# A change to a kernel

A Trainium2 kernel in raw Bass. Each change is traced through the code before it is run; then its result is given, and at the end why.

## The kernel

This version passes the check below. Parts that the changes do not touch are left out, as marked.

~~~python
from contextlib import ExitStack
import concourse.bass as bass
from concourse import mybir
ALU = mybir.AluOpType
ACT = mybir.ActivationFunctionType
AX_X = mybir.AxisListType.X
F32 = mybir.dt.float32
F32R = mybir.dt.float32r
F16 = mybir.dt.float16
P = 128
HEAD = 64
MIN_TILES = 5
EPS = 1e-5
MASKED = -1e30
DMA = 16
PARTS_OUT = 8
def wait(eng, sem, value):
    if isinstance(value, int) and value <= 0:
        return
    eng.wait_ge(sem, value)
# ... lines 21 to 28 left out
def split_lo_dve(nc, lo, src, hi, scale=None):
    if scale is None:
        return nc.vector.tensor_tensor(lo, src, f32(hi), ALU.subtract)
    return nc.vector.scalar_tensor_tensor(out=lo, in0=src, scalar=scale, in1=f32(hi),
                                          op0=ALU.mult, op1=ALU.subtract)
def three_pass(pe, out, pairs, skip=False):
# ... lines 35 to 39 left out
def layer_kernel(nc, x, ctx_t, wq, wk, wv, wo, bo, sq, sk, sv, so, router, w_gate, w_up, w_down, out):
    NTOK, D = x.shape
    TILES = NTOK // P
    DC = D // P
    _, C, TJ = ctx_t.shape
    J = TJ // 2
# ... lines 46 to 48 left out
    GROUPS = TILES // 2
    STEPS = TILES * PAIRS
    EXPERTS, _, F = w_gate.shape
    FC = F // P
    HALF = 512
    SCALE = HEAD ** -0.5
    assert REM == HEAD and DC == 2 and PAIRS == 8 and HALF == 2 * J and E == 2 * HALF
    with ExitStack() as root:
        def sem(name):
            return root.enter_context(nc.semaphore(name))
        def sbuf(stack, name, shape, dt=F32):
            return stack.enter_context(nc.sbuf_tensor(name, shape, dt))
        def psum(stack, name, shape=(P, HALF)):
            return stack.enter_context(nc.psum_tensor(name, list(shape), F32))
        ident = sbuf(root, "ident", [P, P])
        neg_half = sbuf(root, "neg_half", [P, 2])
        zero = sbuf(root, "zero", [P, 1])
        class Weights:
# ... lines 67 to 73 left out
            def split_hi(self, act, n):
                dmas, stage, hi, lo = self.jobs[n]
                act.wait_ge(self.loaded[n], DMA * len(dmas))
                split_hi_act(nc, hi, stage).then_inc(self.his, 1)
            def split_lo(self, dve, n):
                dmas, stage, hi, lo = self.jobs[n]
                dve.wait_ge(self.his, n + 1)
                split_lo_dve(nc, lo, stage, hi).then_inc(self.los, 1)
            def wait_split(self, eng, jobs):
                eng.wait_ge(self.los, jobs)
        def plain_jobs(w, hi, lo, stages):
            w = w.rearrange("(c p) n -> p c n", p=P)
            half = w.shape[1] // 2
# ... lines 87 to 90 left out
        def ln_buffers(stack, phase, rows, own=True):
            return dict(
                rows=rows,
# ... lines 94 to 102 left out
        def ln_stats(dve, ln, g):
            wait(dve, ln["s_xn"], 2 * g)
            for u in range(2):
                nc.vector.bn_stats(ln["stats"][:, u, :], ln["rows"](g, u)).then_inc(ln["s_stats"], 1)
# ... lines 107 to 112 left out
            nc.vector.tensor_scalar(ln["veps"][:], ln["mv"][:, :, 1], EPS, None, ALU.add).then_inc(ln["s_veps"], 1)
# ... lines 114 to 120 left out
                nc.vector.tensor_scalar(dst, ln["rows"](g, u), ln["mv"][:, u, 0:1],
                                        ln["rstd"][:, u:u + 1], ALU.subtract, ALU.mult).then_inc(ln["s_xn"], 1)
        MAX_TILES = 2 * TILES + 1 + (EXPERTS - 2) * MIN_TILES
        ROW = D + EXPERTS + 1
        CAP = NTOK + P
        acc = nc.dram_tensor("acc", (NTOK + P, D), F32, kind="Internal").ap()
        xs_dram = nc.dram_tensor("xs", (EXPERTS * CAP + MAX_TILES * P, ROW), F32, kind="Internal").ap()
# ... lines 128 to 137 left out
        def make_consts(pool):
            nc.gpsimd.memset(ident[:], 0.0).then_inc(s_const, 1)
            nc.gpsimd.memset(neg_half[:], -0.5).then_inc(s_const, 1)
            nc.gpsimd.memset(zero[:], 0.0).then_inc(s_const, 1)
            pool.wait_ge(s_const, 3)
            nc.gpsimd.affine_select(out=ident[:], in_=ident[:], compare_op=ALU.not_equal, fill=1.0, base=0,
                                    pattern=[[-1, P]], channel_multiplier=1).then_inc(s_const, 1)
            pool.wait_ge(s_const, CONSTS)
        with ExitStack() as ph:
            SLOTS = 3
# ... lines 148 to 197 left out
            s_raw = [sem(f"x_ctx_loaded{i}") for i in range(2)]
# ... lines 199 to 230 left out
            def absorption(t, u, p, first, look, drain, late):
# ... lines 232 to 236 left out
                if u == 0 and not drain and late and p < PAIRS - 1:
# ... lines 238 to 248 left out
            def _(sp):
                def load(t, u):
                    wait(sp, s_ctx, 3 * (t - 1))
                    wait(sp, s_rem, t - 1)
                    sp.dma_start(ctx_raw[:, u, 0, :], ctx_t[t, 0:P, :]).then_inc(s_raw[u], DMA)
                    sp.dma_start(ctx_raw[0:REM, u, 1, :], ctx_t[t, P:C, :]).then_inc(s_raw[u], DMA)
                    sp.dma_start(ctx_raw[REM:P, u, 1, :], ctx_t[t, P:C, :]).then_inc(s_raw[u], DMA)
                def load_x(g):
                    wait(sp, s_kept, DMA * (g - SLOTS + 1))
                    sp.dma_start(x_ring[:, g % SLOTS, :, :], x_dram[:, bass.ds(2 * g, 2), :]).then_inc(s_more, DMA)
                def keep_x(g):
                    sp.wait_ge(bo_added, 2 * g + 2)
                    sp.dma_start(x_mid_rows[:, bass.ds(2 * g, 2), :], x_ring[:, g % SLOTS, :, :]).then_inc(s_kept, DMA)
                sp.dma_start(x_ring[:, 0], x_dram[:, 0:2, :]).then_inc(s_x, DMA)
                sp.dma_start(wk_stage[0], wk[0:P, :].rearrange("p (k j) -> p k j", k=2)).then_inc(s_wk, DMA)
                for rows in (slice(0, REM), slice(REM, P)):
                    sp.dma_start(wk_stage[1][rows], wk[P:C, :].rearrange("p (k j) -> p k j", k=2)).then_inc(s_wk, DMA)
# ... lines 266 to 276 left out
                sp.dma_start(blank_dram, pt_sb[:, 4, 0:ROW]).then_inc(s_blank, DMA)
# ... lines 278 to 283 left out
                sp.dma_start(acc[NTOK:NTOK + P, :], blank_dram[:, 0:D]).then_inc(s_fill, DMA)
# ... lines 285 to 293 left out
                sp.wait_ge(s_kept, DMA * GROUPS)
            @block.gpsimd
            def _(pool):
                make_consts(pool)
                nc.gpsimd.memset(pt_sb[:, 4, 0:ROW - 1], 0.0).then_inc(s_blank_row, 1)
                nc.gpsimd.iota(pt_sb[:, 4, ROW - 1:ROW], pattern=[[0, 1]], base=NTOK, channel_multiplier=1,
                               allow_small_or_imprecise_dtypes=True).then_inc(s_blank_row, 1)
                def split_part(t, u, part):
                    raw = ctx_raw[:, u]
                    if part == 0:
                        pool.wait_ge(s_raw[u], 3 * DMA * (t // 2 + 1))
                        wait(pool, v_mm, PAIRS * (t - 1))
                        wait(pool, s_mm, PAIRS * (t - 1))
                        round_pool(nc, cx_hi[:, u, :], raw[:, 0, :], zero).then_inc(s_ctx, 1)
                    if part == 1:
                        round_pool(nc, cr_hi[:, u, :], raw[:, 1, :], zero).then_inc(s_ctx, 1)
# ... lines 310 to 313 left out
                def tile(t, u, first, last, look, drain=False):
                    for p in range(PAIRS):
# ... lines 316 to 328 left out
                        if p == 6 and not first:
# ... lines 330 to 332 left out
                            row = x_ring[:, (t - 1) // 2 % SLOTS, 1 - u, :]
                            nc.gpsimd.tensor_tensor(row, row, bo_b[:], ALU.add).then_inc(bo_added, 1)
# ... lines 335 to 351 left out
            def _(pe):
# ... lines 353 to 375 left out
                def values(n, u, p):
                    jt, half = p % 4, p // 4
                    wait(pe, v_done, n)
                    rows = slice(jt * P, (jt + 1) * P)
                    c = slice(half * HALF, (half + 1) * HALF)
                    three_pass(pe, v_ps[:], hi_lo(cx_hi[:, u, rows], cx_lo[:, u, rows], wv_hi[:, c], wv_lo[:, c]) + [
                        (cr_hi[:, u, rows], wv_rem[:, c]), (cr_lo[:, u, rows], wv_rem[:, c])]).then_inc(v_mm, 1)
# ... lines 383 to 406 left out
                def tile(t, u, first, last, look, drain=False):
                    for p in range(PAIRS):
# ... lines 409 to 411 left out
                        early, late = [absorption(t, u, p, first, look, drain, k) for k in (False, True)]
# ... lines 413 to 498 left out
            def _(act):
# ... lines 500 to 522 left out
                def tile(t, u, first, last, look, drain=False):
                    for p in range(PAIRS):
# ... lines 525 to 527 left out
                        early, late = [absorption(t, u, p, first, look, drain, k) for k in (False, True)]
# ... lines 529 to 538 left out
                        if (not first if p < LAG_S else cur):
# ... lines 540 to 544 left out
                            for b in range(2):
                                ex = nc.scalar.activation(p_sb[:, k, b * J:(b + 1) * J], s_ps[1 - w][:, b * J:(b + 1) * J],
                                                          ACT.Exp, bias=nmax[:, k, b:b + 1], scale=1.0,
                                                          accum_out=rsum[:, k, b:b + 1])
                            ex.then_inc(exp_done, 1)
# ... lines 550 to 573 left out
            def _(dve):
# ... lines 575 to 581 left out
                def absorbed_lo(m, pair, h, two_banks, mid=False):
# ... lines 583 to 586 left out
                    split_lo_dve(nc, rest, four(bank[REM:P, 2 * P:4 * P]), rest).then_inc(qk_done, 1)
# ... lines 588 to 591 left out
                def wk_lo_copy(pair):
                    dve.wait_ge(wk_hi_done, pair + 1)
                    split_lo_dve(nc, wkt_part(wkt_lo, pair), wk_bank(pair)[:], wkt_part(wkt_hi, pair)).then_inc(wk_done, 1)
                def tile(t, u, first, last, look, drain=False):
                    for p in range(PAIRS):
# ... lines 597 to 599 left out
                        early, late = [absorption(t, u, p, first, look, drain, k) for k in (False, True)]
# ... lines 601 to 631 left out
                        if p % 4 == 3 and (not first if p < LAG_PV else cur):
                            dve.wait_ge(ot_hi_done, 2 * t + (1 if p >= LAG_PV else 0))
                            split_lo_dve(nc, ot_part(ot_lo, p), o_ps[:], ot_part(ot_hi, p)).then_inc(ot_done, 1)
                        if p == 5 and not first:
                            dve.wait_ge(y_mm, t)
                            row = x_ring[:, (t - 1) // 2 % SLOTS, 1 - u, :]
                            nc.vector.tensor_tensor(row, y_ps[:, 0:D], row, ALU.add).then_inc(y_added, 1)
# ... lines 639 to 649 left out
                def rem_lo(t, u):
                    dve.wait_ge(s_ctx, 3 * t + 2)
                    split_lo_dve(nc, cr_lo[:, u, :], ctx_raw[:, u, 1, :], cr_hi[:, u, :]).then_inc(s_rem, 1)
                def split_wv_rem():
                    dve.wait_ge(weights.his, V_SPLIT)
                    split_lo_dve(nc, wv_rem[REM:P, :], p_flat[REM:P, E:2 * E], wv_rem[REM:P, :]).then_inc(weights.los, 1)
# ... lines 656 to 667 left out
        x_sb = sbuf(root, "x_sb", [P, TILES, D])
        mask = sbuf(root, "mask", [P, 4, P])
# ... lines 670 to 672 left out
        s_acc_stored, s_scat = sem("f_acc_stored"), sem("f_rows_scattered")
        r_raw = sbuf(root, "r_raw", [P, DC, EXPERTS])
        s_router = sem("router_loaded")
        I32 = mybir.dt.int32
        first_tile = sbuf(root, "first_tile", [P, EXPERTS + 1], I32)
        last_tile = sbuf(root, "last_tile", [P, EXPERTS], I32)
        region = sbuf(root, "region_shift", [P, EXPERTS], I32)
        pairs = sbuf(root, "pairs", [P, 1], I32)
        last_pair = sbuf(root, "last_pair", [P, 1], I32)
        part_done = sbuf(root, "part_done", [P, PARTS_OUT], I32)
        raw = sbuf(root, "e_raw", [P, 3 * DC * F])
        s_raw = [sem(f"e_raw_loaded{i}") for i in range(3)]
        w_hi = sbuf(root, "e_w_hi", [P, 2, 3 * DC * F], F32R)
        w_lo = sbuf(root, "e_w_lo", [P, 2, 3 * DC * F], F32R)
# ... lines 687 to 692 stand in the diff
                eng.dma_start(raw[:, c * GU:(c + 1) * GU].rearrange("p (c f) -> p c f", c=DC),
                              (w_gate, w_up)[c][e].rearrange("(c p) f -> p c f", p=P)).then_inc(s_raw[c], DMA)
            else:
                eng.dma_start(raw[:, 2 * GU:].rearrange("p (c d) -> p c d", c=FC),
                              w_down[e].rearrange("(c p) d -> p c d", p=P)).then_inc(s_raw[c], DMA)
        with ExitStack() as ph:
            wq_hi, wq_lo = w_hi[:, 0, 0:DC * E], w_lo[:, 0, 0:DC * E]
            wk_hi, wk_lo = w_hi[:, 1, 0:DC * E], w_lo[:, 1, 0:DC * E]
            wv_hi, wv_lo = pair_of(ph, "sv", DC * E)
            wo_hi, wo_lo = pair_of(ph, "so", PAIRS * D)
            xt_hi, xt_lo = [a[:, 1, DC * E:DC * E + 4 * DC * P].rearrange("p (x d t) -> p x d t", x=2, d=DC) for a in (w_hi, w_lo)]
# ... lines 704 to 727 left out
            qk_ps = [psum(ph, f"sqk_ps{i}") for i in range(2)]
            v_ps = psum(ph, "sv_ps")
            s_ps = [psum(ph, f"ss_ps{i}") for i in range(2)]
            t_ps = psum(ph, "st_ps")
            o_ps = psum(ph, "so_ps")
            y_ps = psum(ph, "sy_ps")
            s_zero = sem("s_kbd_zeroed")
            qk_mm, qk_hi_done, qk_done = sem("s_qk_mm"), sem("s_qk_hi"), sem("s_qk_split")
            v_mm, v_done = sem("s_v_mm"), sem("s_v_copied")
            xt_mm, xt_hi_done, xt_done = sem("s_xt_mm"), sem("s_xt_hi"), sem("s_xt_split")
            s_mm, sm_done, max_done, exp_done = sem("s_s_mm"), sem("s_masked"), sem("s_max"), sem("s_exp")
            rinv_done, norm_done = sem("s_rinv"), sem("s_norm")
            t_mm, t_done = sem("s_t_mm"), sem("s_t_copied")
# ... lines 741 to 747 stand in the diff
            base = sbuf(ph, "r_base", [P, EXPERTS])
            hist = sbuf(ph, "r_hist", [P, GROUPS + 1])
            rank = sbuf(ph, "r_rank", [P, 4, EXPERTS])
            minus2 = sbuf(ph, "r_minus2", [P, 2, EXPERTS])
            minus1 = sbuf(ph, "r_minus1", [P, 2, 1])
# ... lines 753 to 762 left out
            gates = [sbuf(ph, f"r_gate{i}", [P, 2, 1]) for i in range(3)]
# ... lines 764 to 766 left out
            hs8, hs4, hs2, hs1 = [sbuf(ph, f"r_hs{w}", [P, 2, 2, w]) for w in (8, 4, 2, 1)]
            slot = sbuf(ph, "r_slot", [P, 2, 2, 1], mybir.dt.uint32)
            r_gate, r_gate2 = sbuf(ph, "r_dma_gate", [P, 1]), sbuf(ph, "r_copy_gate", [P, 1])
            late = {n: dict(
                zip(("lg", "e", "tq", "w2"), [sbuf(ph, f"late{n}_{i}", [P, n, EXPERTS]) for i in range(4)]),
# ... lines 772 to 778 stand in the diff
            upto = sbuf(ph, "tiles_upto", [P, EXPERTS + 1])
# ... lines 780 to 785 stand in the diff
            s_rp, pre_mm, s_place, s_base = sem("r_pool_ops"), sem("r_pre_mm"), sem("r_place_done"), sem("r_base_done")
            s_rgate, chain, s_lexp = sem("r_dma_gate_done"), sem("r_late_chain"), sem("r_late_exp")
# ... lines 788 to 794 stand in the diff
                for g in range(4):
                    group(g, g % 2, first=(g == 0), look=True, look2=True)
                with eng.Fori(2, GROUPS // 2 - 1) as i:
                    for x in range(2):
                        group(2 * i + x, x, first=False, look=True, look2=True)
                for x in range(2):
                    group(GROUPS - 2 + x, x, first=False, look=(x == 0))
                group(GROUPS, 0, first=False, look=False, drain=True)
            block = ph.enter_context(nc.Block())
            @block.sync
            def _(sp):
# ... lines 806 to 810 left out
                for c in range(3):
                    load_piece(sp, 0, c)
                for e in range(EXPERTS):
                    first = e * (TILES + 1)
                    sp.dma_start(xs_tiles[first:first + MIN_TILES],
                                 blank_dram.unsqueeze(0).to_broadcast([MIN_TILES, P, ROW])).then_inc(s_fill, DMA)
                acc_rows = acc[0:NTOK, :].rearrange("(t p) d -> p t d", p=P)
                with sp.Fori(0, GROUPS) as g:
                    sp.wait_ge(y_added, g + 1)
                    sp.dma_start(acc_rows[:, bass.ds(2 * g, 2), :], x_sb[:, bass.ds(2 * g, 2), :]).then_inc(s_acc_stored, DMA)
            @block.gpsimd
            def _(pool):
                nc.gpsimd.memset(f32(kbd_hi[:]), 0.0).then_inc(s_zero, 1)
                nc.gpsimd.memset(f32(kbd_lo[:]), 0.0).then_inc(s_zero, 1)
                G = nc.gpsimd
# ... lines 826 to 850 left out
                def slots_of(g):
# ... lines 852 to 856 left out
                    wait(pool, s_scat, 4 * DMA * g)
# ... lines 858 to 871 left out
                def dma_gate(i):
                    wait(pool, s_rgate, i)
                    nc.gpsimd.tensor_tensor(r_gate[:], zero[:], zero[:], ALU.add).then_inc(s_rgate, 1)
                def scatter(index, row):
                    nc.gpsimd.indirect_dma_start(
                        out=xs_dram, out_offset=bass.IndirectOffsetOnAxis(ap=index, axis=0), in_=row,
                        in_offset=None).then_inc(s_scat, DMA)
# ... lines 879 to 903 left out
                def group(g, x, first, look, look2=False, drain=False):
                    for p in range(PAIRS):
# ... lines 906 to 913 left out
                        if p == 7 and not first:
                            wait(pool, s_xf, 2 * g - 2)
                            ln_rstd(pool, ln_f, g - 1)
                            if not drain:
                                pool.wait_ge(ln_f["s_rstd"], g)
                                G.tensor_tensor(shift_f[:], ln_f["mv"][:, :, 0], ln_f["rstd"][:], ALU.mult).then_inc(s_shift, 1)
                                pool.wait_ge(s_shift, 2 * g - 1)
                                G.tensor_tensor(shift_f[:], zero[:].to_broadcast([P, 2]), shift_f[:], ALU.subtract).then_inc(s_shift, 1)
# ... lines 922 to 925 left out
                nc.gpsimd.affine_select(out=mask[:], in_=mask[:], compare_op=ALU.is_ge, fill=MASKED, base=0,
                                        pattern=[[0, 4], [-1, P]], channel_multiplier=1).then_inc(s_mask, 1)
# ... lines 928 to 932 left out
                for e in range(EXPERTS):
                    G.memset(rank[:, :, e:e + 1], float(EXPERTS - e)).then_inc(s_rc, 1)
                    G.memset(base0[:, e:e + 1], float(e * CAP)).then_inc(s_rc, 1)
                for a, v in ((minus2, -2.0), (minus1, -1.0), (c512, 512.0), (onesf, 1.0)) + tuple((a, 1.0) for a in run):
                    G.memset(a[:], v).then_inc(s_rc, 1)
                for s, t in ((0, -4), (1, -2), (2, 2 * GROUPS - 4), (3, 2 * GROUPS - 2)):
                    for u in range(2):
                        G.iota(rows[:, s, u, ROW - 1:ROW], pattern=[[0, 1]], base=(t + u) * P, channel_multiplier=1,
                               allow_small_or_imprecise_dtypes=True).then_inc(s_rc, 1)
                G.memset(blank_sb[:, 0:ROW - 1], 0.0).then_inc(s_rc, 1)
# ... lines 943 to 948 stand in the diff
                G.memset(ones[:], 1.0).then_inc(s_rc, 1)
                pool.wait_ge(s_rc, R_CONSTS - 2)
                G.tensor_tensor(base[:], base0[:], zero[:].to_broadcast([P, EXPERTS]), ALU.add).then_inc(s_rc, 1)
                G.affine_select(out=before[:], in_=ones[:], compare_op=ALU.is_gt, fill=0.0, base=0,
# ... lines 953 to 971 stand in the diff
                    pe.wait_ge(ln["s_xn"], 2 * g + 2)
                    wait(pe, v_done, 4 * g - 2)
                    for d in range(DC):
                        for u in range(2):
                            mm = pe.transpose(v_ps[:, (2 * d + u) * P:(2 * d + u + 1) * P],
                                              ln["xn"][:, u, d * P:(d + 1) * P], ident[:])
                    mm.then_inc(xt_mm, 1)
                def group(g, x, first, look, look2=False, drain=False):
                    for p in range(PAIRS):
                        n = PAIRS * g + p
                        cur, w = not drain, p % 2
                        if cur:
# ... lines 984 to 988 left out
                            for i, (hi, lo) in enumerate(((wq_hi, wq_lo), (wk_hi, wk_lo))):
                                mm = three_pass(pe, qk_ps[w][:, i * 2 * P:(i + 1) * 2 * P], [
                                    o for d in range(DC) for o in hi_lo(
# ... lines 992 to 994 left out
                        if (not first if p < LAG_S else cur):
                            wait(pe, qk_done, n)
                            wait(pe, sm_done, n - 2)
                            for u in range(2):
                                keys = lambda kbd: kbd[:, 1 - w, u, :, :].rearrange("p h j -> p (h j)")
                                rows = slice(u * P, (u + 1) * P)
# ... lines 1001 to 1028 left out
                        if cur and w == 0:
                            half, u = p // 4, p // 2 % 2
                            rows = slice(u * P, (u + 1) * P)
# ... lines 1032 to 1042 left out
                            three_pass(pe, v_ps[:], [
                                o for d in range(DC) for o in hi_lo(
                                    xt_hi[:, x, d, rows], xt_lo[:, x, d, rows],
                                    wv_hi[:, d * E + half * HALF:d * E + (half + 1) * HALF],
                                    wv_lo[:, d * E + half * HALF:d * E + (half + 1) * HALF])]).then_inc(v_mm, 1)
# ... lines 1048 to 1094 left out
                def prefix(bank, c0, of, n):
                    pe.wait_ge(s_rc, R_CONSTS)
# ... lines 1097 to 1108 left out
                pe.wait_ge(qk_done, PAIRS * GROUPS)
                prefix(qk_ps[1], 0, late[4]["both"], 4)
                pe.wait_ge(sm_done, PAIRS * GROUPS - 1)
# ... lines 1112 to 1118 left out
            def _(act):
# ... lines 1120 to 1123 left out
                def group(g, x, first, look, look2=False, drain=False):
                    for p in range(PAIRS):
# ... lines 1126 to 1134 left out
                        if (not first if p < LAG_EXP else cur):
# ... lines 1136 to 1140 left out
                            for k in range(4):
                                ex = nc.scalar.activation(p_sb[:, s, k * P:(k + 1) * P], sm_sb[:, w, k * P:(k + 1) * P],
                                                          ACT.Exp, bias=nmax[:, s, k:k + 1], scale=1.0,
                                                          accum_out=rsum[:, s, k:k + 1])
                            ex.then_inc(exp_done, 1)
# ... lines 1146 to 1164 left out
                        if p == 1 and cur and not (early and g < 3):
                            act.wait_ge(s_lmax, g - 2)
                            for u in range(2):
                                ex = nc.scalar.activation(e_sb[:, u, :], v_ps[:, u * EXPERTS:(u + 1) * EXPERTS], ACT.Exp,
                                                          bias=lmax[:, u:u + 1], scale=1.0, accum_out=esum[:, u:u + 1])
                            ex.then_inc(s_e, 1)
# ... lines 1171 to 1173 left out
                        if p == 6 and cur and not (early and g < 2):
                            if not early or g >= 4:
                                act.wait_ge(s_scat, 4 * DMA * (g - 3))
# ... lines 1177 to 1185 left out
                        if drain and p == 5:
                            for c in range(3):
                                act.wait_ge(s_raw[c], DMA)
                                cut = slice(c * DC * F, (c + 1) * DC * F)
                                split_hi_act(nc, w_hi[:, 0, cut], raw[:, cut]).then_inc(s_whi, 1)
# ... lines 1191 to 1213 left out
                act.wait_ge(s_zero, 2)
# ... lines 1215 to 1220 left out
            def _(dve):
# ... lines 1222 to 1225 left out
                def group(g, x, first, look, look2=False, drain=False):
                    for p in range(PAIRS):
# ... lines 1228 to 1243 left out
                        if p == 6 and not first:
                            dve.wait_ge(y_mm, g)
                            tiles = x_sb[:, bass.ds(2 * g - 2, 2), :].rearrange("p u d -> p (u d)")
                            nc.vector.tensor_tensor(tiles, y_ps[:], tiles, ALU.add).then_inc(y_added, 1)
                        if (not first if p < LAG_S else cur):
                            dve.wait_ge(s_mm, n)
                            wait(dve, exp_done, n - 2)
                            nc.vector.tensor_tensor(sm_sb[:, 1 - w, :], s_ps[1 - w][:],
                                                    mask[:].rearrange("p k j -> p (k j)"), ALU.add).then_inc(sm_done, 1)
# ... lines 1253 to 1286 left out
                def placed(g, bank, c0, dst, n, done, value):
                    dve.wait_ge(pre_mm, g + 1)
                    dve.wait_ge(s_rc, R_CONSTS)
                    wait(dve, s_base, g)
                    V.tensor_tensor(dst[:], bank[:, c0:c0 + n * EXPERTS].rearrange("p (t e) -> p t e", t=n),
                                    base[:].unsqueeze(1).to_broadcast([P, n, EXPERTS]), ALU.add).then_inc(done, 1)
                    dve.wait_ge(done, value)
                    V.tensor_tensor(base[:], base[:], bank[:, c0 + n * EXPERTS:c0 + (n + 1) * EXPERTS], ALU.add).then_inc(s_base, 1)
# ... lines 1295 to 1297 left out
                    V.tensor_copy(hist[:, bass.ds(g + 1, 1)], base[:, EXPERTS - 1:EXPERTS]).then_inc(s_hist, 1)
# ... lines 1299 to 1318 left out
                def first_of_two(i):
# ... lines 1320 to 1322 left out
                    dve.wait_ge(lg_mm, GROUPS - 1 + i)
# ... lines 1324 to 1366 left out
                def slots_late(i):
                    n = 2 if i else 4
                    b = late[n]
                    if i == 0:
                        dve.wait_ge(s_rp, OPS * LATE)
                        number = rows[:, LATE % 2, :, ROW - 1:ROW]
                        V.tensor_tensor(number, number, c512[:], ALU.add).then_inc(s_late_place, 1)
                    placed(LATE + i, s_ps[0] if i else qk_ps[1], 2 * EXPERTS if i else 0, b["place"], n, s_late_place, 5 if i else 2)
# ... lines 1375 to 1379 left out
                    V.tensor_reduce(b["slot_f"][:], hots[:], AX_X, ALU.add).then_inc(s_late_place, 1)
                    dve.wait_ge(s_late_place, 7 if i else 4)
                    V.tensor_copy(b["slot"][:], b["slot_f"][:]).then_inc(s_late, 1)
# ... lines 1383 to 1385 left out
                weights.split_lo(dve, 0)
                xt_lo_copy(0, 0)
                ln_stats(dve, ln, 1)
                for n in range(1, V_SPLIT):
                    weights.split_lo(dve, n)
# ... lines 1391 to 1396 stand in the diff
                                    ALU.subtract, ALU.mult).then_inc(s_xf, 1)
                both_of_two(0)
                gates_of(0)
                slots_late(0)
                first_of_two(1)
                second_of_two(1)
                both_of_two(1)
                gates_of(1)
# ... lines 1405 to 1414 stand in the diff
                    ins.then_inc(s_tables, 1)
                    dve.wait_ge(s_tables, tables[0])
                LOG = P.bit_length() - 1
                last = EXPERTS - 1
                dve.wait_ge(s_base, LATE + 2)
                table(V.tensor_tensor(tiles[:], base[:], base0[:], ALU.subtract))
                table(V.tensor_scalar(cnt_int[:], tiles[:], float(P - 1), None, ALU.add))
                table(V.tensor_scalar(tiles_int[:], cnt_int[:], LOG, None, ALU.arith_shift_right))
                table(V.tensor_scalar(tiles[:], tiles_int[:], float(MIN_TILES), None, ALU.max))
                table(V.tensor_tensor_scan(upto[:, 1:EXPERTS + 1], onesf[:], tiles[:], 0.0, ALU.mult, ALU.add))
                table(V.tensor_copy(first_tile[:], upto[:]))
                table(V.tensor_scalar(pairs[:], first_tile[:, EXPERTS:EXPERTS + 1], 1, None, ALU.arith_shift_right))
                table(V.tensor_scalar(last_pair[:], pairs[:], 2.0, None, ALU.mult))
                table(V.tensor_scalar(last_tile[:], upto[:, 1:EXPERTS + 1], -1.0, None, ALU.add))
                table(V.tensor_tensor(region[:], region0[:], upto[:, 0:EXPERTS], ALU.subtract))
                dve.wait_ge(s_hist, LATE + 1)
                by_part = hist[:, 0:GROUPS].rearrange("p (c s) -> p c s", s=GROUPS // PARTS_OUT)[:, 1:PARTS_OUT, 0]
                done_at = part_done[:, 0:PARTS_OUT - 1]
                table(V.tensor_scalar(done_at, by_part, float(P - 1 - last * CAP), None, ALU.add))
                table(V.tensor_scalar(done_at, done_at, LOG, None, ALU.arith_shift_right))
# ... lines 1435 to 1442 stand in the diff
    TILES = NTOK // P
    DC = D // P
    GROUPS = TILES // 2
    FC = F // P
    GU = DC * F
# ... lines 1448 to 1454 stand in the diff
        "first_tile", "last_tile", "region", "pairs", "last_pair", "part_done")]
    COLS = 2 * GU + FC * D
    PIECES = 3
    CUT = COLS // PIECES
# ... lines 1459 to 1466 stand in the diff
            copy_gate, s_copy_gate = sbuf(ex, "e_copy_gate", [P, 1]), sem("e_copy_gate_done")
            token_out = sbuf(ex, "e_token_out", [P, 1], mybir.dt.uint32)
            xs_in = sbuf(ex, "e_xs_in", [P, 2 * ROW])
            xs_sb = sbuf(ex, "e_xs", [P, ROW])
            xt_hi = sbuf(ex, "e_xt_hi", [P, D], F32R)
            xt_lo = sbuf(ex, "e_xt_lo", [P, D], F32R)
            silu_sb = sbuf(ex, "e_silu", [P, F])
            h_sb = sbuf(ex, "e_h", [P, F])
            ht_hi = sbuf(ex, "e_ht_hi", [P, F], F32R)
            ht_lo = sbuf(ex, "e_ht_lo", [P, F], F32R)
            ys = sbuf(ex, "e_ys", [P, 2 * D])
            xt_ps = psum(ex, "e_xt_ps")
            g_ps = psum(ex, "e_g_ps")
            u_ps = psum(ex, "e_u_ps")
            ht_ps = psum(ex, "e_ht_ps")
            y_ps = psum(ex, "e_y_ps")
            s_moved = sem("e_xs_moved")
            s_xs, s_xs_second, xt_mm, xt_h, xt_l = sem("e_xs_loaded"), sem("e_xs_second"), sem("e_xt_mm"), sem("e_xt_hi_done"), sem("e_xt_split")
            g_mm, u_mm, silu_done, h_done = sem("e_g_mm"), sem("e_u_mm"), sem("e_silu_done"), sem("e_h_done")
# ... lines 1486 to 1491 stand in the diff
            def last_of(eng, e):
                return eng.value_load(last_tile[0:1, e:e + 1], min_val=MIN_TILES * (e + 1) - 1,
                                      max_val=MAX_TILES - MIN_TILES * (EXPERTS - 1 - e) - 1)
            def run_tiles(eng, tile):
                start = 0
                for e in range(EXPERTS):
                    bound = dict(min_val=MIN_TILES * (e + 1), max_val=MAX_TILES - MIN_TILES * (EXPERTS - 1 - e))
                    end = eng.value_load(first_tile[0:1, e + 1:e + 2], **bound)
# ... lines 1500 to 1503 left out
                    with eng.Fori(start + (PIECES + 1), end) as i:
                        tile(i, i - 1, e, e, None)
                    start, last = end, last_of(eng, e)
                return last
            block = ex.enter_context(nc.Block())
            @block.sync
            def _(sp):
# ... lines 1511 to 1518 stand in the diff
                    load_piece(sp, 1, c)
                start = 0
                for e in range(EXPERTS):
# ... lines 1522 to 1532 stand in the diff
                    start = end
                for i in range(2):
                    sp.wait_ge(s_moved, start + i)
                    load_tile(start + i, i, s_xs)
                for c in range(PIECES):
                    sp.wait_ge(s_raw[c], DMA * EXPERTS)
                part = NTOK // PARTS_OUT
                for c in range(PARTS_OUT):
                    if c + 1 < PARTS_OUT:
                        sp.wait_ge(s_added, sp.value_load(part_done[0:1, c:c + 1], min_val=DMA * MIN_TILES * (EXPERTS - 1),
                                                          max_val=DMA * MAX_TILES))
                    else:
                        sp.wait_ge(s_added, DMA * tile_count(sp))
                    sp.dma_start(out[c * part:(c + 1) * part, :].rearrange("(b r) d -> b (r d)", b=32),
                                 acc[c * part:(c + 1) * part, :].rearrange("(b r) d -> b (r d)", b=32)).then_inc(s_out, DMA)
                sp.wait_ge(s_out, PARTS_OUT * DMA)
            @block.gpsimd
            def _(pool):
                def add_rows(i, half):
                    wait(pool, s_added, DMA * i)
                    pool.wait_ge(s_weight, i + 1)
                    pool.wait_ge(s_copy_gate, i + 1)
                    nc.gpsimd.tensor_tensor(copy_gate[:], zero[:], zero[:], ALU.add).then_inc(s_copy_gate, 1)
                    nc.gpsimd.tensor_copy(token_out[:], weight[:, bass.ds(i * TAGS + EXPERTS, 1)]).then_inc(s_out_now, 1)
                    pool.wait_ge(s_out_now, i + 1)
                    pool.wait_ge(y_copied, i + 1)
                    wait(pool, s_out_gate, i)
                    nc.gpsimd.tensor_tensor(out_gate[:], zero[:], zero[:], ALU.add).then_inc(s_out_gate, 1)
# ... lines 1561 to 1579 stand in the diff
                with pool.Fori(left, tile_count(pool)) as i:
                    add_rows(i, 0)
            @block.tensor
            def _(pe):
                def turn_x(i):
                    pe.wait_ge(s_moved, i + 1)
                    wait(pe, xt_l, i)
                    for d in range(DC):
                        mm = pe.transpose(xt_ps[:, d * P:(d + 1) * P], xs_sb[:, d * P:(d + 1) * P], ident[:])
                    mm.then_inc(xt_mm, 1)
                def turn_h(i):
                    wait(pe, h_done, i + 1)
                    wait(pe, ht_l, i)
                    for f in range(FC):
                        mm = pe.transpose(ht_ps[:, f * P:(f + 1) * P], h_sb[:, f * P:(f + 1) * P], ident[:])
                    mm.then_inc(ht_mm, 1)
                def gate_up(i, w):
                    pe.wait_ge(xt_l, i + 1)
                    for base, ps, s in ((0, g_ps, g_mm), (GU, u_ps, u_mm)):
                        three_pass(pe, ps[:], [x for d in range(DC) for x in hi_lo(
                            xt_hi[:, d * P:(d + 1) * P], xt_lo[:, d * P:(d + 1) * P],
                            w_hi[:, w, base + d * F:base + (d + 1) * F], w_lo[:, w, base + d * F:base + (d + 1) * F])]).then_inc(s, 1)
                def down(i, w):
                    pe.wait_ge(ht_l, i + 1)
                    wait(pe, y_copied, i)
                    three_pass(pe, y_ps[:, 0:D], [x for f in range(FC) for x in hi_lo(
                        ht_hi[:, f * P:(f + 1) * P], ht_lo[:, f * P:(f + 1) * P],
                        w_hi[:, w, 2 * GU + f * D:2 * GU + (f + 1) * D],
                        w_lo[:, w, 2 * GU + f * D:2 * GU + (f + 1) * D])]).then_inc(y_mm, 1)
# ... lines 1609 to 1615 left out
                pe.wait_ge(s_wlo, PIECES)
                gate_up(0, 0)
                for e in range(EXPERTS):
                    bound = dict(min_val=MIN_TILES * (e + 1), max_val=MAX_TILES - MIN_TILES * (EXPERTS - 1 - e))
                    if e:
                        pe.wait_ge(s_wlo, PIECES * (e + 1))
# ... lines 1622 to 1629 left out
            def _(act):
                def step(i):
# ... lines 1632 to 1634 left out
                    nc.scalar.copy(weight[:, bass.ds(i * TAGS, TAGS)], xs_sb[:, D:ROW]).then_inc(s_weight, 1)
# ... lines 1636 to 1643 left out
                def y_copy(i, e):
                    act.wait_ge(y_mm, i + 1)
                    wait(act, s_out_now, i)
                    nc.scalar.activation(ys[:, bass.ds((i % 2) * D, D)], y_ps[:, 0:D], ACT.Copy,
                                         scale=weight[:, bass.ds(i * TAGS + e, 1)]).then_inc(y_copied, 1)
                def tile(i, before, e, e_before, piece):
# ... lines 1650 to 1653 left out
                    later = e + 1 if e != e_before else e + 2
                    if kept is not None and later < EXPERTS:
                        act.wait_ge(s_wlo, PIECES * (later - 1) + kept + 1)
                        load_piece(nc.scalar, later, kept)
                    if piece is not None:
                        act.wait_ge(s_raw[piece], DMA * (e + 2))
# ... lines 1660 to 1666 stand in the diff
                step(1)
                last = run_tiles(act, tile)
                ht_hi_copy(last)
                y_copy(last, EXPERTS - 1)
            @block.vector
            def _(dve):
                def move(i):
# ... lines 1674 to 1679 left out
                    nc.vector.tensor_copy(xs_sb[:], xs_in[:, bass.ds(i % 2 * ROW, ROW)]).then_inc(s_moved, 1)
                def xt_lo_copy(i):
                    dve.wait_ge(xt_h, i + 1)
                    split_lo_dve(nc, xt_lo[:], xt_ps[:, 0:D], xt_hi[:]).then_inc(xt_l, 1)
# ... lines 1684 to 1688 left out
                def ht_lo_copy(i):
                    dve.wait_ge(ht_h, i + 1)
                    split_lo_dve(nc, ht_lo[:], ht_ps[:], ht_hi[:]).then_inc(ht_l, 1)
                def tile(i, before, e, e_before, piece):
                    ht_lo_copy(before)
                    product(i)
                    xt_lo_copy(i + 1)
                    move(i + 2)
                    if piece is not None:
# ... lines 1698 to 1704 stand in the diff
                xt_lo_copy(1)
                move(2)
                last = run_tiles(dve, tile)
                ht_lo_copy(last)
def kernel(**inputs):
# ... lines 1710 to 1714 left out
    B, S, D = x.shape
    _, J, C = a["ctx_768"].shape
# ... lines 1717 to 1737 left out
~~~

## The check

Each version is built for the chip and then run in the instruction-level simulator with its race detector on. The run must end, and the outputs must be finite and agree with the reference within bounds. A version can fail by a data race, a semaphore race, a deadlock, NaN or inf, wrong values, a read of memory that it has not written, or a refusal by the build. The simulator fills memory that was never written with NaN and refuses most reads of bytes that still belong to an earlier tile.

## Change 1, to the kernel above

~~~diff
--- before.py
+++ after.py
@@ -687,6 +687,10 @@
         s_whi, s_wlo = sem("e_w_hi_done"), sem("e_w_split")
         blank_sb = sbuf(root, "blank_sb", [P, ROW])
         pad_slot = sbuf(root, "pad_slot", [P, EXPERTS], mybir.dt.uint32)
+        rows = sbuf(root, "f_rows", [P, 4, 2, ROW])
+        late_slot = {n: sbuf(root, f"late{n}_slot", [P, 2, n], mybir.dt.uint32) for n in (4, 2)}
+        stage_of = sbuf(root, "e_stage_of_tile", [P, MIN_TILES], I32)
+        s_ready = sem("e_rows_ready")
         def load_piece(eng, e, c):
             GU = DC * F
             if c < 2:
@@ -741,7 +745,6 @@
             pv_mm, ot_hi_done, ot_done = sem("s_pv_mm"), sem("s_ot_hi"), sem("s_ot_split")
             y_mm, y_added = sem("s_y_mm"), sem("s_y_added")
             LATE = GROUPS - 3
-            rows = sbuf(ph, "f_rows", [P, 4, 2, ROW])
             final_t = sbuf(ph, "f_xt", [P, DC, 2 * P])
             shift_f = sbuf(ph, "f_shift", [P, 2])
             base0 = sbuf(ph, "r_base0", [P, EXPERTS])
@@ -772,7 +775,7 @@
                 col=[sbuf(ph, f"late{n}_c{i}", [P, n]) for i in range(8)],
                 hot=sbuf(ph, f"late{n}_hot", [P, 2, n, EXPERTS]), both=sbuf(ph, f"late{n}_both", [P, n, EXPERTS], F16),
                 place=sbuf(ph, f"late{n}_place", [P, n, EXPERTS]),
-                slot_f=sbuf(ph, f"late{n}_slot_f", [P, 2, n]), slot=sbuf(ph, f"late{n}_slot", [P, 2, n], mybir.dt.uint32)) for n in (4, 2)}
+                slot_f=sbuf(ph, f"late{n}_slot_f", [P, 2, n]), slot=late_slot[n]) for n in (4, 2)}
             tiles_int = sbuf(ph, "tiles_int", [P, EXPERTS], I32)
             cnt_int = sbuf(ph, "cnt_int", [P, EXPERTS], I32)
             tiles = sbuf(ph, "tiles_of", [P, EXPERTS])
@@ -780,6 +783,7 @@
             region0 = sbuf(ph, "region0", [P, EXPERTS])
             onesf = sbuf(ph, "r_onesf", [P, EXPERTS])
             row_number = sbuf(ph, "r_row_number", [P, 1])
+            full_at = sbuf(ph, "r_full_at", [P, MIN_TILES])
             s_rc, s_xf = sem("r_const"), sem("f_row_normed")
             fx_mm, fx_copied, lg_mm = sem("f_x_mm"), sem("f_x_copied"), sem("f_lg_mm")
             s_lmax, s_e, s_gap = sem("r_lmax_done"), sem("r_e_done"), sem("r_gap_exp")
@@ -788,7 +792,7 @@
             s_best, s_eq = sem("r_best_done"), sem("r_eq_done")
             s_late, s_tables, s_late_place, s_hist = sem("r_late_slots"), sem("r_tables"), sem("r_late_placed"), sem("r_hist")
             OPS, FIRST, BOTH, GAP = 29, 7, 13, 16
-            R_CONSTS = 2 * EXPERTS + 8 + 8 + 8
+            R_CONSTS = 2 * EXPERTS + 8 + 8 + 9
             LATE_EXP, LATE_BOTH, LATE_GAP, LATE_OPS = 2, 14, 18, 24
             LAG_S, LAG_EXP, LAG_NORM, LAG_T, LAG_PV = 1, 2, 3, 4, 5
             def run_groups(eng, group):
@@ -943,6 +947,8 @@
                 for a, base_ in ((blank_sb[:, ROW - 1:ROW], NTOK), (row_number[:], 0)):
                     G.iota(a, pattern=[[0, 1]], base=base_, channel_multiplier=1,
                            allow_small_or_imprecise_dtypes=True).then_inc(s_rc, 1)
+                G.iota(full_at[:], pattern=[[P, MIN_TILES]], base=P, channel_multiplier=0,
+                       allow_small_or_imprecise_dtypes=True).then_inc(s_rc, 1)
                 G.iota(region0[:], pattern=[[TILES + 1, EXPERTS]], base=0, channel_multiplier=0,
                        allow_small_or_imprecise_dtypes=True).then_inc(s_rc, 1)
                 G.memset(upto[:, 0:1], 0.0).then_inc(s_rc, 1)
@@ -953,19 +959,9 @@
                                 pattern=[[1, P]], channel_multiplier=-1).then_inc(s_rc, 1)
                 pool.wait_ge(s_rc, R_CONSTS)
                 run_groups(pool, group)
-                pool.wait_ge(s_late, 1)
-                dma_gate(LATE)
-                for t in range(4):
-                    for k in range(2):
-                        scatter(late[4]["slot"][:, k, t:t + 1], rows[:, (LATE % 2, 2)[t // 2], t % 2, :])
-                pool.wait_ge(s_late, 2)
-                dma_gate(LATE + 1)
-                for u in range(2):
-                    for k in range(2):
-                        scatter(late[2]["slot"][:, k, u:u + 1], rows[:, 3, u, :])
-                pool.wait_ge(s_late, 3)
-                dma_gate(LATE + 2)
-                scatter(pad_slot[:, 0:1], blank_sb[:])
+                pool.wait_ge(s_scat, 4 * LATE * DMA)
+                wait(pool, s_rgate, LATE)
+                nc.gpsimd.tensor_tensor(r_gate[:], zero[:], zero[:], ALU.add).then_inc(s_ready, 1)
             @block.tensor
             def _(pe):
                 def turn_x(g):
@@ -1391,6 +1387,7 @@
                 dve.wait_ge(s_mask, 3)
                 run_groups(dve, group)
                 second_of_two(0)
+                V.tensor_scalar(stage_of[:], full_at[:], base[:, 0:1], 1.0, ALU.is_gt, ALU.add)
                 dve.wait_ge(ln_f["s_rstd"], GROUPS)
                 for u in range(2):
                     V.tensor_scalar(rows[:, 3, u, 0:D], of_self(GROUPS - 1, u), ln_f["mv"][:, u, 0:1], ln_f["rstd"][:, u:u + 1],
@@ -1405,10 +1402,6 @@
                 slots_late(1)
                 dve.wait_ge(s_base, LATE + 2)
                 V.tensor_scalar(pad_slot[:], base[:], row_number[:, 0:1], None, ALU.add).then_inc(s_late, 1)
-                for c in range(3):
-                    cut = slice(c * DC * F, (c + 1) * DC * F)
-                    dve.wait_ge(s_whi, c + 1)
-                    split_lo_dve(nc, w_lo[:, 0, cut], raw[:, cut], w_hi[:, 0, cut]).then_inc(s_wlo, 1)
                 tables = [0]
                 def table(ins):
                     tables[0] += 1
@@ -1435,8 +1428,8 @@
                 table(V.tensor_scalar(done_at, done_at, upto[:, last:last + 1], float(DMA), ALU.add, ALU.mult))
         tables = dict(first_tile=first_tile, last_tile=last_tile, region=region, pairs=pairs, last_pair=last_pair, part_done=part_done)
         moe(nc, sem, sbuf, psum, xs_dram, s_scat, ident, raw, s_raw, load_piece, (w_hi, w_lo, s_whi, s_wlo),
-            (blank_sb, pad_slot), tables, w_gate.shape, acc, s_acc_stored, MAX_TILES, out)
-def moe(nc, sem, sbuf, psum, xs_dram, s_scat, ident, raw, s_raw, load_piece, split, pads, tables, shape, acc,
+            (blank_sb, pad_slot, rows, late_slot, stage_of, s_ready), zero, tables, w_gate.shape, acc, s_acc_stored, MAX_TILES, out)
+def moe(nc, sem, sbuf, psum, xs_dram, s_scat, ident, raw, s_raw, load_piece, split, unplaced, zero, tables, shape, acc,
         s_acc_stored, MAX_TILES, out):
     EXPERTS, D, F = shape
     NTOK = out.shape[0]
@@ -1448,7 +1441,7 @@
     xs_tiles = xs_dram.rearrange("(t p) r -> t p r", p=P)
     ROW = xs_tiles.shape[2]
     w_hi, w_lo, s_whi, s_wlo = split
-    blank_sb, pad_slot = pads
+    blank_sb, pad_slot, rows, late_slot, stage_of, s_ready = unplaced
     TAGS = EXPERTS + 1
     SLOT_TILES = MAX_TILES + 1
     first_tile, last_tile, region, pairs, last_pair, part_done = [tables[k] for k in (
@@ -1459,8 +1452,6 @@
     assert COLS == CUT * PIECES and MIN_TILES > PIECES + 1
     with ExitStack() as ph:
         weight = sbuf(ph, "slot_tags", [P, (SLOT_TILES + 1) * TAGS])
-        zero = sbuf(ph, "e_zero", [P, 1])
-        s_zero = sem("e_zero_set")
         with ExitStack() as ex:
             warm = sbuf(ex, "e_warm", [P, 1])
             s_warm = sem("e_silu_table")
@@ -1486,6 +1477,7 @@
             ht_mm, ht_h, ht_l = sem("e_ht_mm"), sem("e_ht_hi_done"), sem("e_ht_split")
             y_mm, y_copied, s_added = sem("e_y_mm"), sem("e_y_weighted"), sem("e_ys_added")
             s_weight, s_out_now, s_out = sem("e_weight_kept"), sem("e_token_out_set"), sem("out_stored")
+            ready_gate = sbuf(ex, "e_ready_gate", [P, 1])
             out_gate, s_out_gate = sbuf(ex, "e_out_gate", [P, 1]), sem("e_out_gate_done")
             def tile_count(eng):
                 return eng.value_load(first_tile[0:1, EXPERTS:EXPERTS + 1], min_val=MIN_TILES * EXPERTS, max_val=MAX_TILES)
@@ -1511,8 +1503,11 @@
                 def load_tile(i, row, landed):
                     sp.dma_start(xs_in[:, bass.ds(i % 2 * ROW, ROW)],
                                  xs_tiles[bass.ds(row, 1)].rearrange("t p r -> p (t r)")).then_inc(landed, DMA)
-                sp.wait_ge(s_scat, (4 * GROUPS + 1) * DMA)
+                def rows_of_tile(t):
+                    sp.wait_ge(s_ready, sp.value_load(stage_of[0:1, t:t + 1], min_val=1, max_val=2))
+                rows_of_tile(0)
                 load_tile(0, 0, s_xs)
+                rows_of_tile(1)
                 load_tile(1, 1, s_xs_second)
                 sp.wait_ge(s_wlo, PIECES)
                 for c in range(PIECES):
@@ -1522,11 +1517,15 @@
                     bound = dict(min_val=MIN_TILES * (e + 1), max_val=MAX_TILES - MIN_TILES * (EXPERTS - 1 - e))
                     end = sp.value_load(first_tile[0:1, e + 1:e + 2], **bound)
                     shift = sp.value_load(region[0:1, e:e + 1], min_val=0, max_val=(TILES + 1) * e) if e else 0
-                    if e == 1:
-                        sp.wait_ge(s_scat, DMA * (4 * GROUPS + EXPERTS))
                     for i in range(0 if e else 2, MIN_TILES):
+                        if e == 0:
+                            rows_of_tile(i)
+                        if e == 1 and i == MIN_TILES - 1:
+                            sp.wait_ge(s_ready, 3)
                         sp.wait_ge(s_moved, start + i)
                         load_tile(start + i, start + i + shift, s_xs)
+                    if e == 0:
+                        sp.wait_ge(s_ready, 2)
                     with sp.Fori(start + MIN_TILES, end) as i:
                         sp.wait_ge(s_moved, i)
                         load_tile(i, i + shift, s_xs)
@@ -1561,19 +1560,34 @@
                     pool.indirect_dma_start(
                         out=acc, out_offset=bass.IndirectOffsetOnAxis(ap=token_out[:], axis=0), in_=ys[:, half * D:(half + 1) * D],
                         in_offset=None, compute_op=ALU.add).then_inc(s_added, DMA)
-                nc.gpsimd.memset(zero[:], 0.0).then_inc(s_zero, 1)
-                pool.wait_ge(s_zero, 1)
-                pool.wait_ge(s_scat, (4 * GROUPS + 1) * DMA)
-                wait(pool, s_copy_gate, 0)
+                def scatter(index, row):
+                    nc.gpsimd.indirect_dma_start(
+                        out=xs_dram, out_offset=bass.IndirectOffsetOnAxis(ap=index, axis=0), in_=row,
+                        in_offset=None).then_inc(s_scat, DMA)
+                def rows_placed(dmas):
+                    pool.wait_ge(s_scat, dmas * DMA)
+                    nc.gpsimd.tensor_tensor(ready_gate[:], zero[:], zero[:], ALU.add).then_inc(s_ready, 1)
                 nc.gpsimd.tensor_tensor(copy_gate[:], zero[:], zero[:], ALU.add).then_inc(s_copy_gate, 1)
-                for e in range(1, EXPERTS):
-                    nc.gpsimd.indirect_dma_start(
-                        out=xs_dram, out_offset=bass.IndirectOffsetOnAxis(ap=pad_slot[:, e:e + 1], axis=0), in_=blank_sb[:],
-                        in_offset=None).then_inc(s_scat, DMA)
+                for t in range(4):
+                    for k in range(2):
+                        scatter(late_slot[4][:, k, t:t + 1], rows[:, ((GROUPS - 3) % 2, 2)[t // 2], t % 2, :])
+                for u in range(2):
+                    for k in range(2):
+                        scatter(late_slot[2][:, k, u:u + 1], rows[:, 3, u, :])
+                scatter(pad_slot[:, 0:1], blank_sb[:])
+                rows_placed(4 * GROUPS + 1)
                 pool.wait_ge(s_acc_stored, GROUPS * DMA)
-                for half in range(2):
-                    add_rows(half, half)
-                with pool.Fori(1, pool.value_load(pairs[0:1, 0:1], min_val=MIN_TILES * EXPERTS // 2, max_val=MAX_TILES // 2)) as j:
+                PADDED = 4
+                for i in range(2 * PADDED):
+                    add_rows(i, i % 2)
+                    if i < PADDED:
+                        for e in (2 * i + 1, 2 * i + 2):
+                            if e < EXPERTS:
+                                scatter(pad_slot[:, e:e + 1], blank_sb[:])
+                    if i == PADDED:
+                        pool.wait_ge(s_ready, 2)
+                        rows_placed(4 * GROUPS + EXPERTS)
+                with pool.Fori(PADDED, pool.value_load(pairs[0:1, 0:1], min_val=MIN_TILES * EXPERTS // 2, max_val=MAX_TILES // 2)) as j:
                     for half in range(2):
                         add_rows(2 * j + half, half)
                 left = pool.value_load(last_pair[0:1, 0:1], min_val=MIN_TILES * EXPERTS // 2 * 2, max_val=MAX_TILES)
@@ -1660,7 +1674,6 @@
                         cut = slice(piece * CUT, (piece + 1) * CUT)
                         split_hi_act(nc, w_hi[:, (e + 1) % 2, cut], raw[:, cut]).then_inc(s_whi, 1)
                     y_copy(before, e_before)
-                act.wait_ge(s_zero, 1)
                 nc.scalar.activation(warm[:], zero[:], ACT.Silu).then_inc(s_warm, 1)
                 step(0)
                 rest(0)
@@ -1698,7 +1711,14 @@
                         dve.wait_ge(s_whi, PIECES * (e + 1) + piece + 1)
                         cut = slice(piece * CUT, (piece + 1) * CUT)
                         split_lo_dve(nc, w_lo[:, (e + 1) % 2, cut], raw[:, cut], w_hi[:, (e + 1) % 2, cut]).then_inc(s_wlo, 1)
+                def first_lo(c):
+                    cut = slice(c * CUT, (c + 1) * CUT)
+                    dve.wait_ge(s_whi, c + 1)
+                    split_lo_dve(nc, w_lo[:, 0, cut], raw[:, cut], w_hi[:, 0, cut]).then_inc(s_wlo, 1)
+                first_lo(0)
+                first_lo(1)
                 move(0)
+                first_lo(2)
                 xt_lo_copy(0)
                 move(1)
                 product(0)
~~~

### Trace

1. Hunks in order.
   - Root gains `rows` (4·2·ROW floats), `late_slot`, `stage_of` and `s_ready`. `rows` and the late `slot` tiles leave `ph`.
   - `full_at` is new, and `R_CONSTS` rises by 1 with one iota.
   - The late scatters and the scatter of pad 0 leave the Pool tail of this block. A wait on `s_scat` and an increment of `s_ready` replace them.
   - DVE computes `stage_of`. The `w_lo` splits of expert 0 leave this block.
   - `moe` takes the extra names, and its own `zero` and `s_zero` go. `ready_gate` is new.
   - SP waits on `s_ready` through `stage_of`. Pool does the late scatters, the pads between `add_rows` calls, and `Fori(PADDED, ...)`.
   - ACT drops its `s_zero` wait. DVE gains `first_lo`.

2. Does the constant count agree? One iota on `full_at[:]` adds one increment, and the constant goes from +8 to +9. After `ones`, `pool.wait_ge(s_rc, R_CONSTS - 2)` leaves the `base` add and the `before` select, which are two. The count holds. `pattern=[[P, MIN_TILES]], base=P` gives 128, 256, 384, 512, 640.

3. Is `stage_of` legal and right? It is int32 out, with an fp32 SBUF input, the `[P,1]` scalar `base[:, 0:1]` and immediate 1.0. It gives (128(t+1) > base) + 1, so 1 or 2, inside `min_val=1, max_val=2`. If base is 300: t=0 and t=1 give 1, and t=2 gives 2. Equality (base 256, t=1) gives 1, and the tile is exactly full. `base0` for e=0 is 0, so base is a row count.

4. Is `base` fresh there? The Trainium skill (VectorE page) warns that a same-engine read after write through a `[P,1]` scalar is stale without a semaphore. `placed` writes `base` with `.then_inc(s_base, 1)`, and the `hist` copy reads `base` afterwards. Lines 1295 to 1297 between them are left out. `s_hist` is awaited at LATE+1, so the last run group has also gone through that copy. The router work of `second_of_two(0)` also lies between. No printed line shows a missing wait. The next write of `base` is in `slots_late(0)`, and before it `placed` waits on `done`, which a DVE instruction after the read increments.

5. Does `stage_of` reach SP? It has no increment of its own. Later DVE instructions are incremented and awaited (`table`), and the block then ends. `first_tile` is likewise read by SP in the next block with no semaphore wait, so the block boundary carries the order. `late_slot`, `pad_slot` and `rows[:, 3]` cross the same boundary. Their lost `s_late` waits concerned only the removed scatters.

6. Semaphore `s_scat`. Run groups issue 4 each for LATE = GROUPS-3 groups, giving 4·GROUPS-12. The wait `4 * LATE * DMA` is met by exactly those, then `s_ready` becomes 1. In `moe` there are 8 + 4 + 1 = 13 scatters, total 4·GROUPS+1, as `rows_placed(4 * GROUPS + 1)` asks. Then `s_ready` is 2. The pads are e = 1,2 / 3,4 / 5,6 / 7,(8) for i = 0..3. With EXPERTS = 8 (the halving buffers `hs8, hs4, hs2, hs1` fit this) there are seven, total 4·GROUPS+8, which matches `rows_placed(4 * GROUPS + EXPERTS)`. With 16 experts it would hang, but the expert count itself is not printed.

7. Could `s_ready` waits be met by different increments? All three come from Pool, each after a full `s_scat` count. `pool.wait_ge(s_ready, 2)` precedes the third, and that also orders the two writes of `ready_gate`. No ambiguity.

8. Hang between SP and Pool? SP stops before expert 1's i=4, at earliest tile 9, until `s_ready` is 3. Pool needs `add_rows(0)` to `add_rows(4)`, hence `y_copied` 5, which is `y_copy(4)` in ACT's tile 5. DVE tile 5 ends in `move(7)`. Tiles up to 8 are loadable: tile 8 waits `s_moved` 8, so `move(7)`. Nothing there needs tile 9. If expert 0 is longer, SP has gone further still. First trips: `rows_of_tile(1)` may wait for 2, which Pool supplies without any tile work. `s_wlo` PIECES comes from `first_lo(0..2)`. `move(0)` sits before `first_lo(2)` and needs only tile 0, which SP loads before its `s_wlo` wait. No cycle.

9. Pool loop coverage. Static i = 0..7, then j from 4 gives i = 8. The least pair count is 20, so nothing is repeated or skipped. The first `add_rows` finds `s_copy_gate` 1 from the kept gate. The half `i % 2` agrees with `ys` in `y_copy`.

10. Expert 0 split. `first_lo` cuts by CUT, while the second phase's hi used DC·F. COLS = 2·DC·F + FC·D and FC·D = (F/128)·256 = 2F = DC·F, so CUT = DC·F. `s_whi` counts 1..3 match. `raw` is overwritten only after `sp.wait_ge(s_wlo, PIECES)`. PE's `pe.wait_ge(s_wlo, PIECES)` guards `w_lo`.

11. Are early loads racing with scatters? For expert 0, a tile marked 1 is wholly below `base`, and late rows and pad 0 go at or above it. Tiles from MIN_TILES on wait for 2. For expert 1, late rows are finished, since `sp.wait_ge(s_ready, 2)` came first. Its tiles i = 0..3 are loaded while the pad for e=1 may write rows base[1]..base[1]+127. These lie in tiles 0..3 only if expert 1 has fewer than 512 rows. Blank rows then go onto prefilled blank rows, whose last column need not be the same, and a race may be reportable. GROUPS must divide by PARTS_OUT = 8, so NTOK ≥ 2048, mean count ≥ 512. At 4096 the mean is 1024, and 512 is far off. The size is not printed. Experts 2..7 follow the wait for 3.

12. Lifetimes and space. `rows` is now alive in `moe`, and in the second phase it merely changes stack. The growth there is a few dozen bytes per partition. `moe` gains about 8.5 KB but is without the phase buffers, and the total cannot be formed. `zero` is the root tile set by `make_consts`, so ACT's warm and Pool's gates read written bytes.

13. Weighing. No certain fault appears. The riskiest access is SP's load of expert 1's tiles 0..3 beside pad 1. It closes with `if e == 1 and i == MIN_TILES - 1: sp.wait_ge(s_ready, 3)` provided expert 1 holds at least 512 rows. If it does not, a data race may come first. The forecast is a pass, with that data-dependent race as the main doubt.

Verdict before the run: it passes the check (chance of passing: 70 in 100).

### Result

The version passed the check. It also gave the right result on a Trainium2 chip.

## Why change 1 passed

A near version deadlocked:

~~~text
DeadlockException: Deadlock detected!
simulate(): machine quiescent with 5 timeline(s) still parked — deadlock:
  Core 0: SP waits for PL, PL waits for ACT, ACT waits for PE, PE waits for DVE, DVE waits for SP.
  The program has branches, so an instruction said to be still to come may never run.
  Core 0: SP is stuck at I-11589 (EventSemaphore, just before kernel.py:1504): e_rows_ready (Sem167) is 2 and must be >= 3. PL I-12730 (TensorTensor, kernel.py:1569) would add 1, but comes 5 instructions after I-12723, where PL is stuck.
[cut]
~~~

From that version to this one:

~~~diff
--- before.py
+++ after.py
@@ -1518,9 +1518,9 @@
                     end = sp.value_load(first_tile[0:1, e + 1:e + 2], **bound)
                     shift = sp.value_load(region[0:1, e:e + 1], min_val=0, max_val=(TILES + 1) * e) if e else 0
-                    if e == 1:
-                        sp.wait_ge(s_ready, 3)
                     for i in range(0 if e else 2, MIN_TILES):
                         if e == 0:
                             rows_of_tile(i)
+                        if e == 1 and i == MIN_TILES - 1:
+                            sp.wait_ge(s_ready, 3)
                         sp.wait_ge(s_moved, start + i)
                         load_tile(start + i, start + i + shift, s_xs)
@@ -1576,10 +1576,9 @@
                         scatter(late_slot[2][:, k, u:u + 1], rows[:, 3, u, :])
                 scatter(pad_slot[:, 0:1], blank_sb[:])
+                rows_placed(4 * GROUPS + 1)
                 pool.wait_ge(s_acc_stored, GROUPS * DMA)
                 PADDED = 4
                 for i in range(2 * PADDED):
                     add_rows(i, i % 2)
-                    if i == 0:
-                        rows_placed(4 * GROUPS + 1)
                     if i < PADDED:
                         for e in (2 * i + 1, 2 * i + 2):
~~~

The easiest place to break is the loop SP → DVE → PE → ACT → Pool → SP around the third increment of `s_ready`. Pool reaches `rows_placed(4 * GROUPS + EXPERTS)` only after `add_rows(4, 0)`, which waits for `y_copied` at 5. `y_copy(4)` is issued in ACT's tile 5. Its `y_mm` needs `ht_lo_copy(4)`, which DVE issues after `move(6)`, the end of its tile 4. So tile 6 must be loaded before SP may stop for the 3.

The near version waits for 3 before expert 1's first tile. If expert 0 has 5 or 6 tiles, tile 6 is never loaded. The message fits: `e_rows_ready` is 2 and must be 3, and the chain ends in "DVE waits for SP". That Pool's I-12723 is the `y_copied` wait of `add_rows(4, 0)` is likely, not named.

Here `if e == 1 and i == MIN_TILES - 1:` delays the wait to tile 9 at the earliest, so tiles up to 8 can load.

The other hunk moves `rows_placed(4 * GROUPS + 1)` ahead of all `add_rows`, so the 2 that `rows_of_tile` may ask for needs no tile work. The near run had already reached 2, so this hunk did not decide it; its own hang is not run. The deciding rule, that a waited count must be reachable without the waiter's later work, comes from code and message.

The trace in hindsight. The forecast was right. Step 8 decided it: SP's wait for 3 comes at earliest before tile 9, while `add_rows(4)` needs only `y_copy(4)` in ACT's tile 5. Step 4 rested partly on left-out lines for the freshness of `base`; step 6 took EXPERTS = 8 as a guess; step 11 took expert 1 to hold at least 512 rows, a size not printed. For the checked inputs, the clean run settles that pad 1 raises no race with the early loads of expert 1 and that the pad count is reachable. It does not settle other row counts: with few rows in experts 0 and 1 the overlap of step 11 may still stand in this version, and whether the checked inputs have such counts is not printed.

To carry over. When a producer's late signal is interleaved with pipelined tile work, count for the smallest first expert how many tiles must be loaded before that signal can fire, and check that the loader's wait for it comes after that tile.
